# Four transformer layers: cross-attention, each with a different feed-forward block

A Trainium2 kernel in raw Bass, and a series of changes to it. Each change is traced through the code, then its result is given.

A first loop of 16 passes carries two batch elements at a time, as two interleaved generator lanes, through the cross-attentions `L0` to `L3` and the first three feed-forward blocks, and stores the result in `scratch`. A second loop of 8 passes runs four lanes through the last feed-forward block, reading `scratch` and writing `out`. Each of the four compute engines has one semaphore per loop; `done` adds 1 per counted instruction, and `wait` turns a `Mark` into the pass number times the signals per pass, plus the mark's number, plus 1 for the increment that each semaphore gets before its loop. Transfers on the sync queue have their own semaphores (`t.loaded_x`, `t.loaded_c`, `t.stored`), which rise by 16 per transfer. The eight PSUM banks are handed round by `Banks`, whose `take` waits for the last readers, and the marks in `before` hold a pass behind the one ahead of it.

## The inputs

The reference program's inputs, by name, type and shape:

~~~text
x: float32 [32, 128, 256]
ctx_768: float32 [32, 128, 192]
g_xattn: float32 [4]
g_ffn: float32 [4]
L0_xattn_Wq: float32 [256, 256]
L0_xattn_bq: float32 [256]
L0_xattn_Wkv: float32 [512, 192]
L0_xattn_bkv: float32 [512]
L0_xattn_Wo: float32 [256, 256]
L0_xattn_bo: float32 [256]
L0_ffn_w1: float32 [1024, 256]
L0_ffn_conv_w: float32 [1024, 1, 3]
L0_ffn_conv_b: float32 [1024]
L0_ffn_w2: float32 [256, 1024]
L1_xattn_w_q: float32 [256, 1024]
L1_xattn_w_k: float32 [192, 1024]
L1_xattn_w_v: float32 [192, 1024]
L1_xattn_w_out: float32 [1024, 256]
L1_xattn_b_out: float32 [256]
L1_ffn_router_w: float32 [256, 8]
L1_ffn_router_b: float32 [8]
L1_ffn_expert_w: float32 [8, 256, 256]
L1_ffn_expert_b: float32 [8, 256]
L2_xattn_Wq: float32 [256, 256]
L2_xattn_bq: float32 [256]
L2_xattn_Wk: float32 [192, 256]
L2_xattn_bk: float32 [256]
L2_xattn_Wv: float32 [192, 256]
L2_xattn_bv: float32 [256]
L2_xattn_Wo: float32 [256, 256]
L2_xattn_bo: float32 [256]
L2_ffn_n1_w: float32 [256]
L2_ffn_qkv_w: float32 [768, 256]
L2_ffn_o_w: float32 [256, 256]
L2_ffn_n2_w: float32 [256]
L2_ffn_gate_w: float32 [8, 256]
L2_ffn_up_w: float32 [1024, 256]
L2_ffn_down_w: float32 [256, 1024]
L3_xattn_Wq: float32 [256, 256]
L3_xattn_bq: float32 [256]
L3_xattn_Wk: float32 [192, 256]
L3_xattn_bk: float32 [256]
L3_xattn_Wv: float32 [192, 256]
L3_xattn_bv: float32 [256]
L3_xattn_Wo: float32 [256, 256]
L3_xattn_bo: float32 [256]
L3_ffn_qweights: int32 [6, 256, 256]
L3_ffn_scales: float32 [6, 256, 16]
L3_ffn_biases: float32 [6, 256]
L3_ffn_lora_a: float32 [6, 32, 256]
L3_ffn_lora_b: float32 [6, 256, 32]
L3_ffn_ln_gamma: float32 [3, 256]
L3_ffn_ln_beta: float32 [3, 256]
~~~

## The kernel

This version passes the check below. Parts that the changes do not touch are left out, as marked.

~~~python
from contextlib import ExitStack
import numpy as np
import concourse.bass as bass
from concourse import mybir
F32 = mybir.dt.float32
BF16 = mybir.dt.bfloat16
I32 = mybir.dt.int32
ALU = mybir.AluOpType
ACT = mybir.ActivationFunctionType
AX = mybir.AxisListType
B, S, D, C = 32, 128, 256, 192
P = 128
KD = D // P
CC, KC = 96, 2
H = 16
CH = 4
BANK = 512
LANES_A, LANES_B = 2, 4
HID0, HID2, E1 = 1024, 1024, 8
LN_EPS, RMS_EPS = 1e-5, 1e-6
MAGIC = 1.5 * 2.0**23
MASKED = -1e9
GROUP, RANK, BLOCKS = 16, 32, 3
PAIRED = ["L0", "L2", "L3"]
class Mark:
    def __init__(self, engine, number):
        self.engine, self.number = engine, number
class Engine:
    def __init__(self, nc, queue, sem):
        self.nc, self.q, self.sem = nc, queue, sem
        self.count, self.loop, self.per_pass = 0, None, 0
        self.seen = {}
    def enter(self, sem, loop, per_pass):
        self.sem, self.loop, self.per_pass = sem, loop, per_pass
        self.count, self.seen = 0, {}
    def wait_apart(self, *marks):
        self.wait(*marks)
        self.q.sem_inc(self.passed, 1)
    def done(self, instruction):
        self.count += 1
        instruction.then_inc(self.sem, 1)
        return Mark(self, self.count)
    def wait(self, *marks):
        for m in marks:
            if m is None or self.seen.get(m.engine, -1) >= m.number:
                continue
            self.seen[m.engine] = m.number
            e = m.engine
            value = m.number if e.loop is None else e.loop * e.per_pass + m.number + 1
            self.q.wait_ge(e.sem, value)
class Banks:
    def __init__(self, tensor, readers):
        self.tensor = tensor
        self.free = [(n, list(readers)) for n in range(8)]
    def take(self, writer):
        n, readers = self.free.pop(0)
        writer.wait(*readers)
        return n
    def give(self, n, *readers):
        self.free.append((n, list(readers)))
    def view(self, n, width=BANK, rows=P):
        return self.tensor[0:rows, n, 0:width]
def round_robin(lanes):
    lanes = list(lanes)
    started = [lanes.pop(0)]
    step = 0
    while started or lanes:
        for lane in list(started):
            try:
                next(lane)
            except StopIteration:
                started.remove(lane)
        step += 1
        if lanes and step % 3 == 0:
            started.append(lanes.pop(0))
def build(nc, a, out, signals):
    ctx = ExitStack()
    with ctx:
        def sb(name, shape, dt=F32):
            return ctx.enter_context(nc.sbuf_tensor(name, shape, dt))
        def sem(name):
            return ctx.enter_context(nc.semaphore(name))
        scratch = nc.dram_tensor("after_L3_xattn", (B, S, D), F32, kind="Internal").ap()
        psum = ctx.enter_context(nc.psum_tensor("psum", [P, 8, BANK], F32))
        pe = Engine(nc, nc.tensor, sem("pe_setup"))
        dve = Engine(nc, nc.vector, sem("dve_setup"))
        act = Engine(nc, nc.scalar, sem("act_setup"))
        pool = Engine(nc, nc.gpsimd, sem("pool_setup"))
        engines = {"pe": pe, "dve": dve, "act": act, "pool": pool}
        for name, e in engines.items():
            e.passed = sem(name + "_passed")
        loop_sems = {(l, e): sem(f"{e}_{l}") for l in "ab" for e in engines}
        s_load = sem("s_load")
        loaded = [0]
        def load(dst, src):
            nc.sync.dma_start(dst, src).then_inc(s_load, 16)
            loaded[0] += 16
        ident = sb("ident", [P, P])
        ident_bf = sb("ident_bf", [P, P], BF16)
        ones = sb("ones", [P, P])
        parity = sb("parity", [P, 2])
        causal = sb("causal", [P, P])
        minus_half = sb("minus_half", [P, 1])
        gates = sb("gates", [P, 8])
        first_of = sb("first_of", [P, E1])
        magic = sb("magic", [P, 2])
        load(gates[:, 0:4], a["g_xattn"].rearrange("(o n) -> o n", o=1).to_broadcast([P, 4]))
        load(gates[:, 4:8], a["g_ffn"].rearrange("(o n) -> o n", o=1).to_broadcast([P, 4]))
        w = {}
        def matrix(name, src, k, n, rows=P):
            w[name] = sb("w_" + name, [rows, k, n])
            load(w[name][:], src.rearrange("(k p) n -> p k n", k=k))
        def columns(name, src, n):
            w[name] = sb("w_" + name, [P, n])
            load(w[name][:], src)
        setup_ctx = ExitStack()
        def row(name, src, n):
            w[name] = setup_ctx.enter_context(nc.sbuf_tensor("w_" + name, [1, n], F32))
            load(w[name][:], src.rearrange("(o n) -> o n", o=1))
        for l in PAIRED:
            matrix(l + "q", a[l + "_wq"], KD, D)
            matrix(l + "k", a[l + "_wk"], KC, D, CC)
# ... lines 123 to 149 left out
        for l in PAIRED:
            w[l + "bv"] = setup_ctx.enter_context(nc.sbuf_tensor(l + "bv", [P, KD], F32))
# ... lines 152 to 154 left out
        raw = [setup_ctx.enter_context(nc.sbuf_tensor(f"raw{n}", [P, HID0 * KD], F32)) for n in range(2)]
        load(raw[0][:].rearrange("p (k n) -> p k n", k=KD), a["L0_w1"].rearrange("(k p) n -> p k n", p=P))
        load(raw[1][:].rearrange("p (k n) -> p k n", n=D), a["L0_w2"].rearrange("(k p) n -> p k n", p=P))
        norms = setup_ctx.enter_context(nc.sbuf_tensor("norms", [P, 2, KD], F32))
        load(norms[:, 0, :], a["L2s_n1"])
        load(norms[:, 1, :], a["L2s_n2"])
        bvb = setup_ctx.enter_context(nc.sbuf_tensor("bvb", [P, len(PAIRED), KD, P], F32))
        absum = setup_ctx.enter_context(nc.sbuf_tensor("absum", [P, 4], F32))
# ... lines 163 to 195 left out
        def scale(name, by):
            return dve.q.tensor_scalar(w[name][:], w[name][:], by, None, ALU.mult)
# ... lines 198 to 242 left out
        def lane_buffers(n):
            t = Lane()
            def buf(name, shape, dt=F32):
                return lane_ctx.enter_context(nc.sbuf_tensor(f"{name}_{n}", shape, dt))
# ... lines 247 to 269 left out
            t.row_scale = t.brd
            t.loaded_x, t.loaded_c = sem(f"loaded_x_{n}"), sem(f"loaded_c_{n}")
            t.stored = sem(f"stored_{n}")
            return t
        lanes = [lane_buffers(n) for n in range(LANES_A)]
        for t in lanes:
            nc.sync.wait_ge(dve.sem, weights_ready.number)
            nc.sync.dma_start(t.x_in[:], a["x"][t.n]).then_inc(t.loaded_x, 16)
            nc.sync.dma_start(t.ctxT[:], a["ctxT"][t.n].rearrange("(k p) s -> p k s", k=KC)).then_inc(t.loaded_c, 16)
        pe.wait(weights_ready)
        act.wait(weights_ready)
        pool.wait(weights_ready)
        def layernorm(t, src, extra_rms=False):
            m = dve.done(dve.q.bn_stats(t.stats[:], src))
            dve.wait_apart(m)
            m = dve.done(dve.q.bn_aggr(t.mv[:], t.stats[:]))
            dve.wait(m)
            m = dve.done(dve.q.tensor_scalar(t.tiny[:, 0:1], t.mv[:, 1:2], LN_EPS, None, ALU.add))
            pool.wait(m)
            m = pool.done(pool.q.tensor_tensor(t.tiny[:, 1:2], t.tiny[:, 0:1], minus_half[:], ALU.pow))
            dve.wait(m)
            return dve.done(dve.q.tensor_scalar(t.xn[:], src, t.mv[:, 0:1], t.tiny[:, 1:2],
                                                ALU.subtract, ALU.mult))
        def transpose_to(dst, src, chunks, src_ready, evac=None):
            evac = evac or act
            for k0 in range(0, chunks, 4):
# ... lines 296 to 302 left out
                view = psum[:, b, 0:len(ks) * P].rearrange("p (k s) -> p k s", s=P)
                if evac is act:
                    m = act.done(act.q.activation(dst[:, k0:ks[-1] + 1, :], view, ACT.Copy))
                else:
                    m = dve.done(dve.q.tensor_copy(dst[:, k0:ks[-1] + 1, :], view))
                banks.give(b, m)
            return m
        def project_T(wt, src, chunks, rows, ready, outs, b):
            pe.wait(ready)
            for j, n in enumerate(outs):
                for k in range(chunks):
                    last = pe.q.matmul(psum[:, b, j * P:(j + 1) * P], wt[0:rows, k, n * P:(n + 1) * P],
                                       src[0:rows, k, :], start=k == 0, stop=k == chunks - 1)
            return pe.done(last)
        def softmax_chunk(t, c, b, scale, clip, masked, ready):
# ... lines 318 to 332 left out
            return act.done(act.q.activation(flat, flat, ACT.Exp, scale=scale))
        def attention(t, l, x_ready, kv=None, kv_rows=CC, clip=None, masked=False, kv_wait=None):
            wide = l == "L1"
            dh = 64 if wide else 16
            kv = t.ctxT if kv is None else kv
            scale = dh ** -0.5
            vh = t.v[:].rearrange("p h d -> p (h d)")[:, 0:H * (dh + 1)].rearrange("p (h d) -> p h d", h=H)
            v_ones = pool.done(pool.q.memset(vh[:, :, dh:dh + 1], 1.0))
            kv_wait = kv_wait or (lambda: None)
            if wide:
                for half in range(2):
                    for name, src, rows, dst, evac in (("q", t.xnT, P, t.qT, act), ("k", kv, kv_rows, t.kT, dve)):
                        b = banks.take(pe)
                        if name == "k":
                            kv_wait()
                        m = project_T(w[l + name], src, KD, rows, x_ready, range(4 * half, 4 * half + 4), b)
                        evac.wait(m)
                        view = psum[:, b, :].rearrange("p (k s) -> p k s", s=S)
                        dst_ = dst[:, 4 * half:4 * half + 4, :]
                        if evac is act:
                            q_ready = m = act.done(act.q.activation(dst_, view, ACT.Copy))
                        else:
                            k_ready = m = dve.done(dve.q.tensor_copy(dst_, view))
                        banks.give(b, m)
# ... lines 357 to 369 left out
                heads = [[2 * m + r for m in range(4 * g, 4 * g + 4)] for g in range(2) for r in range(2)]
            else:
                b = banks.take(pe)
                m = project_T(w[l + "q"], t.xnT, KD, P, x_ready, range(KD), b)
                act.wait(m)
                for k in range(KD):
                    src = psum[:, b, k * P:(k + 1) * P]
                    if l == "self":
                        q_ready = act.q.activation(t.qT[:, k, :], src, ACT.Copy)
                    else:
                        q_ready = act.q.activation(t.qT[:, k, :], src, ACT.Identity, bias=w[l + "bq"][:, k:k + 1])
                q_ready = act.done(q_ready)
# ... lines 382 to 384 left out
                kv_wait()
                m = project_T(w[l + "k"], kv, KD, kv_rows, x_ready, range(KD), b)
                dve.wait(m)
                for k in range(KD):
                    for par in range(2):
                        src, mask = psum[:, b, k * P:(k + 1) * P], parity[:, par:par + 1]
                        if l == "self":
                            k_ready = dve.q.tensor_scalar(t.kT[:, 2 * k + par, :], src, mask, None, ALU.mult)
                        else:
                            k_ready = dve.q.tensor_scalar(t.kT[:, 2 * k + par, :], src, w[l + "bk"][:, k:k + 1], mask,
                                                          ALU.add, ALU.mult)
# ... lines 396 to 409 left out
            def scores(c):
                b = banks.take(pe)
                pe.wait(q_ready, k_ready)
                if wide:
                    for j, h in enumerate(heads[c]):
                        r = 64 * (h % 2)
                        last = pe.q.matmul(psum[:, b, j * S:(j + 1) * S], t.qT[r:r + 64, h // 2, :],
                                           t.kT[r:r + 64, h // 2, :], start=True, stop=True)
                else:
                    r = 32 * c
                    for k in range(2):
# ... lines 421 to 428 left out
            o3 = t.o[:, 0:H * dh].rearrange("p (h d) -> p h d", h=H)
            whole = None if wide else banks.take(pe)
            eT_free = [None, None]
            pe.wait(v_ready, v_ones)
            for c in range(4):
# ... lines 434 to 437 left out
                m = pe.done(last)
                evac = act if c % 2 == 0 else dve
                evac.wait(m, eT_free[c % 2])
                eT = t.eT[:, c % 2].rearrange("p h s -> p (h s)")
                if evac is act:
                    m = act.done(act.q.activation(eT, psum[:, b, :], ACT.Copy))
                else:
                    m = dve.done(dve.q.tensor_copy(eT, psum[:, b, :]))
                banks.give(b, m)
                yield
                if c + 2 < 4:
                    soft[c + 2] = scores(c + 2)
                    yield
                ob = banks.take(pe) if wide else whole
                pe.wait(m)
                for j, h in enumerate(heads[c]):
                    at = (j if wide else h) * (dh + 1)
                    last = pe.q.matmul(psum[:, ob, at:at + dh + 1], t.eT[:, c % 2, j, :], vh[:, h, :],
                                       start=True, stop=True)
# ... lines 457 to 482 left out
        def cross_attention(t, l, src, src_wait=None, clip=None, kv_wait=None):
            m = layernorm(t, src)
            pool.wait(m)
            x_b = pool.done(pool.q.tensor_tensor(t.x[:], src, out_bias[l][:], ALU.add))
            t.x_in_free = x_b
            xnT_ready = transpose_to(t.xnT, t.xn, KD, m)
            yield
            yield from attention(t, l, xnT_ready, clip=clip, kv_wait=kv_wait)
            dve.wait(t.result_ready, x_b)
            x_ready = dve.done(dve.q.tensor_tensor(t.x[:], psum[:, t.result, 0:D], t.x[:], ALU.add))
            banks.give(t.result, x_ready)
            dve.wait(x_ready)
            t.x_ready = x_ready
            yield
        def quantise(t, src, width, ready, col):
            dve.wait(ready)
            dve.wait(dve.done(dve.q.tensor_reduce(t.tiny[:, col:col + 1], src, AX.X, ALU.max, apply_absolute_value=True)))
        def bitlinear_ffn(t):
# ... lines 501 to 606 left out
            dve.wait(m, sc_ready)
            t.x_ready = dve.done(dve.q.scalar_tensor_tensor(t.x[:], psum[:, b, 0:D], sc, t.x[:], ALU.mult, ALU.add))
            banks.give(b, t.x_ready)
            dve.wait(t.x_ready)
            yield
        def moe_ffn(t):
# ... lines 613 to 660 left out
            dve.wait(m)
            t.x_ready = dve.done(dve.q.tensor_tensor(t.x[:], psum[:, b, 0:D], t.x[:], ALU.add))
            banks.give(b, t.x_ready)
            dve.wait(t.x_ready)
            yield
        def transformer_ffn(t):
# ... lines 667 to 672 left out
            def rms(src, ready):
                act.wait(ready)
                m = act.done(act.q.activation(un[:], src, ACT.Square, accum_out=ms))
                pool.wait_apart(m)
                m = pool.done(pool.q.tensor_scalar(rr, ms, 1.0 / D, RMS_EPS, ALU.mult, ALU.add))
                pool.wait(m)
                m = pool.done(pool.q.tensor_tensor(f1, rr, minus_half[:], ALU.pow))
                dve.wait(m)
                return dve.done(dve.q.tensor_scalar(un[:], src, f1, None, ALU.mult))
            un_ready = rms(u[:], u_ready)
            unT_ready = transpose_to(t.xnT, un, KD, un_ready)
            yield
            yield from attention(t, "self", unT_ready, kv=t.xnT, kv_rows=P, masked=True)
            dve.wait(t.result_ready)
            u_ready = dve.done(dve.q.tensor_tensor(u[:], psum[:, t.result, 0:D], u[:], ALU.add))
            banks.give(t.result, u_ready)
            un_ready = rms(u[:], u_ready)
            dve.wait(u_ready)
            x_u = dve.done(dve.q.scalar_tensor_tensor(t.x[:], u[:], g, t.x[:], ALU.mult, ALU.add))
            unT_ready = transpose_to(t.xnT, un, KD, un_ready)
            yield
            b = banks.take(pe)
            pe.wait(unT_ready)
            for k in range(KD):
                last = pe.q.matmul(psum[:, b, 0:E1], t.xnT[:, k, :], w["gate"][:, k, :], start=k == 0, stop=k == KD - 1)
            m = pe.done(last)
            lg, top, sm = t.tiny[:, 8:16], t.tiny[:, 16:24], t.tiny[:, 6:7]
            dve.wait(m)
            dve.wait(dve.done(dve.q.tensor_reduce(sm, psum[:, b, 0:E1], AX.X, ALU.max)))
            m = dve.done(dve.q.tensor_scalar(lg, psum[:, b, 0:E1], sm, None, ALU.subtract))
            banks.give(b, m)
            act.wait(m)
            m = act.done(act.q.activation(lg, lg, ACT.Exp, accum_out=sm))
            dve.wait_apart(m)
            dve.wait(dve.done(dve.q.max(top, lg)))
            dve.wait(dve.done(dve.q.reciprocal(sm, sm)))
            dve.wait(dve.done(dve.q.tensor_scalar(top[:, 0:2], top[:, 0:2], sm, None, ALU.mult)))
            dve.wait(dve.done(dve.q.tensor_tensor(rr, top[:, 0:1], top[:, 1:2], ALU.add)))
            dve.wait(dve.done(dve.q.tensor_scalar(f1, rr, 1e-9, None, ALU.add)))
            dve.wait(dve.done(dve.q.reciprocal(f2, f1)))
            f_ready = dve.done(dve.q.tensor_scalar(f2, f2, rr, None, ALU.mult))
            yield
            marks = []
            for half in range(2):
                b = banks.take(pe)
                m = project_T(w["up"], t.xnT, KD, P, unT_ready, range(4 * half, 4 * half + 4), b)
                act.wait(m)
                view = psum[:, b, :].rearrange("p (k s) -> p k s", s=S)
                sl = slice(4 * half, 4 * half + 4)
                m = act.done(act.q.activation(t.hid[:, sl, :], view, ACT.Tanh, scale=0.5))
                dve.wait(m)
                m = dve.done(dve.q.scalar_tensor_tensor(t.act[:, sl, :], t.hid[:, sl, :], 1.0, view, ALU.add, ALU.mult))
                banks.give(b, m)
                marks.append(m)
                yield
            b = banks.take(pe)
            for k in range(8):
                pe.wait(marks[k // 4])
                last = pe.q.matmul(psum[:, b, 0:D], t.act[:, k, :], w["down"][:, k, :], start=k == 0, stop=k == 7)
            m = pe.done(last)
            dve.wait(m, f_ready, x_u)
            t.x_ready = dve.done(dve.q.scalar_tensor_tensor(t.x[:], psum[:, b, 0:D], f2, t.x[:], ALU.mult, ALU.add))
            banks.give(b, t.x_ready)
            dve.wait(t.x_ready)
            yield
        for t in lanes:
            t.un = lane_ctx.enter_context(nc.sbuf_tensor(f"un_{t.n}", [P, D], F32))
        for e in range(E1):
            m = pool.q.memset(first_of[:, e:e + 1], float(E1 - e))
        first_ready = pool.done(m)
        dve.wait(first_ready)
        pe.wait(consts_ready, dve_consts)
        act.wait(consts_ready)
        passes_a = B // LANES_A
        for name, e in engines.items():
            e.q.sem_inc(loop_sems["a", name], 1)
        for t in lanes:
            nc.sync.sem_inc(t.stored, 1)
        with nc.Fori(0, passes_a) as i:
            for name, e in engines.items():
                e.enter(loop_sems["a", name], i, signals.get(("a", name), 1))
            before = [Mark(e, 0) for e in engines.values()]
            banks = Banks(psum, before)
            def lane_a(t):
                for e in (dve, pool):
                    e.wait(*before)
                    e.q.wait_ge(t.loaded_x, 16 * i + 16)
                    e.q.wait_ge(t.stored, 16 * i + 1)
                def ctx_loaded():
                    pe.q.wait_ge(t.loaded_c, 16 * i + 16)
                yield from cross_attention(t, "L0", t.x_in[:], kv_wait=ctx_loaded)
                nc.sync.wait_ge(pool.sem, i * pool.per_pass + t.x_in_free.number + 1)
                nc.sync.dma_start(t.x_in[:], a["x"][(i + 1) % passes_a * LANES_A + t.n]).then_inc(t.loaded_x, 16)
                yield from bitlinear_ffn(t)
                yield from cross_attention(t, "L1", t.x[:])
                yield from moe_ffn(t)
                yield from cross_attention(t, "L2", t.x[:], clip=10000.0)
                yield from transformer_ffn(t)
                yield from cross_attention(t, "L3", t.x[:])
                nc.sync.wait_ge(dve.sem, i * dve.per_pass + t.x_ready.number + 1)
                nc.sync.dma_start(scratch[i * LANES_A + t.n], t.x[:]).then_inc(t.stored, 16)
                nc.sync.dma_start(t.ctxT[:], a["ctxT"][(i + 1) % passes_a * LANES_A + t.n]
                                  .rearrange("(k p) s -> p k s", k=KC)).then_inc(t.loaded_c, 16)
            round_robin(lane_a(t) for t in lanes)
            for name, e in engines.items():
                signals["a", name] = e.count
        for t in lanes:
            for q in (nc.sync, nc.vector):
                q.wait_ge(t.loaded_x, 16 * (passes_a + 1))
                q.wait_ge(t.loaded_c, 16 * (passes_a + 1))
                q.wait_ge(t.stored, 16 * passes_a + 1)
        a_done = {name: (loop_sems["a", name], passes_a * signals["a", name] + 1) for name in engines}
        for e in list(engines.values()):
            for s, v in a_done.values():
                e.q.wait_ge(s, v)
        for s, v in a_done.values():
            nc.sync.wait_ge(s, v)
        lane_ctx.close()
        bctx = ExitStack()
        lane_ctx = bctx
        def sb2(name, shape, dt=F32):
            return bctx.enter_context(nc.sbuf_tensor(name, shape, dt))
        NL = 2 * BLOCKS
        s_load_b = sem("s_load_b")
        wl = sb2("wl", [P, NL, KD, D])
        qw = sb2("qw", [P, NL, KD, D], I32)
        sct = sb2("sct", [P, NL, KD, D])
        la = sb2("la", [RANK, NL, D])
        lb = sb2("lb", [RANK, NL, D])
        bias = sb2("bias", [1, NL, D])
        gamma = sb2("gamma", [P, BLOCKS, KD])
        beta = sb2("beta", [P, BLOCKS, KD])
        nb = [0]
        def load_b(dst, src):
            nc.sync.dma_start(dst, src).then_inc(s_load_b, 16)
            nb[0] += 16
        for n in range(NL):
            load_b(qw[:, n], a["L3_q"][n].rearrange("(k p) o -> p k o", p=P))
            for k in range(KD):
                for g in range(P // GROUP):
                    load_b(sct[g * GROUP:(g + 1) * GROUP, n, k, :],
                           a["L3_s"][n, k * (P // GROUP) + g:k * (P // GROUP) + g + 1, :].to_broadcast([GROUP, D]))
        load_b(la[:], a["L3_la"].rearrange("n r d -> r n d"))
        load_b(lb[:], a["L3_lb"].rearrange("n r o -> r n o"))
        load_b(bias[:], a["L3_ffn_biases"].rearrange("(u n) o -> u n o", u=1))
        load_b(gamma[:], a["L3_gamma"])
        load_b(beta[:], a["L3_beta"])
        for e in (pe, dve, act):
            e.q.wait_ge(s_load_b, nb[0])
        setup_b = {name: sem(f"{name}_setup_b") for name in engines}
        for name, e in engines.items():
            e.enter(setup_b[name], None, 0)
        m = dve.done(dve.q.tensor_scalar(wl[:], qw[:], 1.0 / 7.5, -1.0, ALU.mult, ALU.add))
        dve.wait(m)
        base_ready = dve.done(dve.q.tensor_tensor(wl[:], wl[:], sct[:], ALU.mult))
        for n in range(NL):
            for k in range(KD):
                last = pe.q.matmul(psum[:, n, k * D:(k + 1) * D], la[:, n, k * P:(k + 1) * P], lb[:, n, :],
                                   start=True, stop=True)
        m = pe.done(last)
        dve.wait(m, base_ready)
        for n in range(NL):
            flat = wl[:, n].rearrange("p k o -> p (k o)")
            wl_ready = dve.done(dve.q.tensor_tensor(flat, flat, psum[:, n, :], ALU.add))
        lanes_b = []
        for n in range(LANES_B):
            t = Lane()
            t.n = n
            t.x_in = sb2(f"bx_in_{n}", [P, D])
            t.x = sb2(f"bx_{n}", [P, D])
            t.h = sb2(f"bh_{n}", [P, D])
            t.out = sb2(f"bout_{n}", [P, D])
            t.xn = sb2(f"bxn_{n}", [P, D])
            t.hT = sb2(f"bhT_{n}", [P, KD, S])
            t.yT = sb2(f"byT_{n}", [P, KD, S])
            t.stats = sb2(f"bstats_{n}", [P, 6])
            t.mv = sb2(f"bmv_{n}", [P, 2])
            t.tiny = sb2(f"btiny_{n}", [P, 4])
            t.loaded, t.stored = sem(f"b_loaded_{n}"), sem(f"b_stored_{n}")
            nc.sync.dma_start(t.x_in[:], scratch[n]).then_inc(t.loaded, 16)
            lanes_b.append(t)
        pe.wait(wl_ready)
        act.wait(wl_ready)
        pool.wait(wl_ready)
        passes_b = B // LANES_B
        for name, e in engines.items():
            e.q.sem_inc(loop_sems["b", name], 1)
        for t in lanes_b:
            nc.sync.sem_inc(t.stored, 1)
        with nc.Fori(0, passes_b) as i:
            for name, e in engines.items():
                e.enter(loop_sems["b", name], i, signals.get(("b", name), 1))
            before = [Mark(e, 0) for e in engines.values()]
            banks = Banks(psum, before)
            def linear(t, n, srcT, ready):
                b = banks.take(pe)
                pe.wait(ready)
                pe.q.matmul(psum[:, b, 0:D], ones[0:1, :], bias[:, n, :], start=True, stop=False)
                for k in range(KD):
                    last = pe.q.matmul(psum[:, b, 0:D], srcT[:, k, :], wl[:, n, k, :], start=False, stop=k == KD - 1)
                return b, pe.done(last)
            def lane_b(t):
                dve.wait(*before)
                dve.q.wait_ge(t.loaded, 16 * i + 16)
                m = dve.done(dve.q.tensor_copy(t.x[:], t.x_in[:]))
                dve.wait(m)
                xn_free = layernorm(t, t.x_in[:])
                nc.sync.wait_ge(dve.sem, i * dve.per_pass + xn_free.number + 1)
                nc.sync.dma_start(t.x_in[:], scratch[(i + 1) % passes_b * LANES_B + t.n]).then_inc(t.loaded, 16)
                dve.wait(xn_free)
                h_ready = dve.done(dve.q.tensor_copy(t.h[:], t.xn[:]))
                yield
                for blk in range(BLOCKS):
                    hT_ready = transpose_to(t.hT, t.h, KD, h_ready)
                    yield
                    b, y = linear(t, 2 * blk, t.hT, hT_ready)
                    dve.wait(y)
                    m = layernorm(t, psum[:, b, 0:D])
                    banks.give(b, m)
                    yield
                    b = banks.take(pe)
                    pe.wait(m)
                    for k in range(KD):
                        last = pe.q.transpose(psum[:, b, k * P:(k + 1) * P], t.xn[:, k * P:(k + 1) * P], ident[:])
                    m = pe.done(last)
                    act.wait(m)
                    for k in range(KD):
                        m = act.q.activation(t.yT[:, k, :], psum[:, b, k * P:(k + 1) * P], ACT.Gelu,
                                             scale=gamma[:, blk, k:k + 1], bias=beta[:, blk, k:k + 1])
                    m = act.done(m)
                    banks.give(b, m)
                    yield
                    b, y = linear(t, 2 * blk + 1, t.yT, m)
                    dve.wait(y, h_ready)
                    h_ready = dve.done(dve.q.tensor_tensor(t.h[:], psum[:, b, 0:D], t.h[:], ALU.add))
                    banks.give(b, h_ready)
                    yield
                dve.wait(h_ready)
                dve.q.wait_ge(t.stored, 16 * i + 1)
                m = dve.done(dve.q.scalar_tensor_tensor(t.out[:], t.h[:], gf["L3"], t.x[:], ALU.mult, ALU.add))
                nc.sync.wait_ge(dve.sem, i * dve.per_pass + m.number + 1)
                nc.sync.dma_start(out[i * LANES_B + t.n], t.out[:]).then_inc(t.stored, 16)
            round_robin(lane_b(t) for t in lanes_b)
            for name, e in engines.items():
                signals["b", name] = e.count
        for t in lanes_b:
            nc.sync.wait_ge(t.loaded, 16 * (passes_b + 1))
            nc.sync.wait_ge(t.stored, 16 * passes_b + 1)
        bctx.close()
_OUT = (B, S, D)
def program(arrays):
    import concourse.bacc as bacc
    signals = {}
    for final in (False, True):
        nc = bacc.Bacc("TRN2", target_bir_lowering=False, num_devices=1)
        a = {n: nc.dram_tensor("in_" + n, v.shape, mybir.dt.from_np(v.dtype), kind="ExternalInput").ap()
             for n, v in arrays.items()}
        out = nc.dram_tensor("out", _OUT, F32, kind="ExternalOutput").ap()
        build(nc, a, out, signals)
    return nc
def kernel(**inputs):
    from concourse.bass_utils import run_bass_kernel_spmd
    x = {n: np.asarray(v) for n, v in inputs.items()}
    c = np.ascontiguousarray
    arrays = {n: c(x[n]) for n in (
        "x", "g_xattn", "g_ffn", "L1_ffn_router_b", "L1_ffn_expert_b", "L3_ffn_biases")}
    def columns(v):
        v = v.reshape(*v.shape[:-1], -1, P)
        return c(np.moveaxis(v, -1, 0))
    arrays["ctxT"] = c(x["ctx_768"].transpose(0, 2, 1))
    kv = x["L0_xattn_Wkv"].reshape(H, 2, D // H, C)
    bkv = x["L0_xattn_bkv"].reshape(H, 2, D // H)
    arrays["L0_wq"] = c(x["L0_xattn_Wq"].T)
    arrays["L0_bq"] = columns(x["L0_xattn_bq"])
    arrays["L0_wk"], arrays["L0_wv"] = (c(kv[:, n].reshape(D, C).T) for n in range(2))
    arrays["L0_bk"], arrays["L0_bv"] = (columns(bkv[:, n].reshape(D)) for n in range(2))
    arrays["L0_wo"] = c(x["L0_xattn_Wo"].T)
    arrays["L0_bo"] = c(x["L0_xattn_bo"])
    for l in ("L2", "L3"):
        for n in "qkvo":
            arrays[f"{l}_w{n}"] = c(x[f"{l}_xattn_W{n}"])
            arrays[f"{l}_b{n}"] = (c if n == "o" else columns)(x[f"{l}_xattn_b{n}"])
    arrays["L1_wq"], arrays["L1_wk"], arrays["L1_wv"] = (c(x["L1_xattn_w_" + n]) for n in "qkv")
    arrays["L1_wo"], arrays["L1_bo"] = c(x["L1_xattn_w_out"]), c(x["L1_xattn_b_out"])
    arrays["L1_router"] = c(x["L1_ffn_router_w"])
    arrays["L1_experts"] = c(x["L1_ffn_expert_w"].transpose(1, 0, 2).reshape(D, E1 * D))
    arrays["L0_w1"], arrays["L0_w2"] = c(x["L0_ffn_w1"].T), c(x["L0_ffn_w2"].T)
    arrays["L0_convb"] = columns(x["L0_ffn_conv_b"])
    arrays["L2s_n1"], arrays["L2s_n2"] = columns(x["L2_ffn_n1_w"]), columns(x["L2_ffn_n2_w"])
    arrays["L3_gamma"], arrays["L3_beta"] = columns(x["L3_ffn_ln_gamma"]), columns(x["L3_ffn_ln_beta"])
    arrays["L0_conv"] = c(x["L0_ffn_conv_w"][:, 0, :])
    qkv = x["L2_ffn_qkv_w"].reshape(3, D, D)
    for n, name in enumerate("qkv"):
        arrays["L2s_w" + name] = c(qkv[n].T)
    arrays["L2s_wo"] = c(x["L2_ffn_o_w"].T)
    arrays["L2s_gate"], arrays["L2s_up"], arrays["L2s_down"] = (c(x[f"L2_ffn_{n}_w"].T) for n in ("gate", "up", "down"))
    arrays["L3_q"] = c(x["L3_ffn_qweights"].transpose(0, 2, 1))
    arrays["L3_s"] = c(x["L3_ffn_scales"].transpose(0, 2, 1))
    arrays["L3_la"] = c(x["L3_ffn_lora_a"])
    arrays["L3_lb"] = c(x["L3_ffn_lora_b"].transpose(0, 2, 1))
    nc = program(arrays)
    r = run_bass_kernel_spmd(nc, [{"in_" + n: v for n, v in arrays.items()}], core_ids=[0])
    return r.results[0]["out"]
~~~

## The check

Each version is built for the chip and then run in the instruction-level simulator with its race detector on. The run must end, and the outputs must be finite and agree with the reference within bounds. A version can fail by a data race (a PSUM bank conflict among them), a semaphore race, a deadlock, NaN or inf, wrong values, a read of memory that it has not written, or a refusal by the build. The simulator fills memory that was never written with NaN and refuses most reads of bytes that still belong to an earlier tile.

## Change 1, to the kernel above

~~~diff
--- before.py
+++ after.py
@@ -46,7 +46,7 @@
                 continue
             self.seen[m.engine] = m.number
             e = m.engine
-            value = m.number if e.loop is None else e.loop * e.per_pass + m.number + 1
+            value = m.number if e.loop is None else e.loop * e.per_pass + m.number
             self.q.wait_ge(e.sem, value)
 class Banks:
     def __init__(self, tensor, readers):
~~~

In `Engine.wait`, the value waited for inside a loop becomes `e.loop * e.per_pass + m.number`, one lower than before, while the loops' starting `sem_inc` calls stay. Two things are to be checked: whether a wait on a `Mark` inside a loop is met only once that mark's own instruction has finished, and whether the `before` marks hold a pass until every engine's previous pass has ended.

Each loop semaphore starts at 1, through `e.q.sem_inc(loop_sems["a", name], 1)`, and each counted instruction adds 1. Instruction number k of the first pass therefore brings the count to k + 1, while the wait now asks for k. In `layernorm`, lane 0's `bn_stats` is the first instruction that DVE counts. Its mark is 1, `dve.wait_apart(m)` asks `dve.sem` for 1, and that value stands there before `bn_stats` has run. `bn_aggr` may then read `t.stats` while `bn_stats` is still writing it. The Trainium skill's page "VectorE: DVE Perf Modes" states that the drain between two Vector instructions does not make such a read safe, and that a semaphore between them does.

The `before` marks have number 0. When the earlier passes have ended, a count is 1 + loop × per_pass, and only loop × per_pass is asked for, so the last instruction of each engine may still be running. That second fault needs a second pass; the race on `t.stats` comes in the first.

Verdict: it fails with a data race.

Result: the version failed with a data race.

~~~text
RaceCondition: Single-core race (core 0)
READ(stats_0) without proper synchronization with prior op WRITE(stats_0) which is DVE instruction #45, but this READ is only synchronized with DVE instructions through #44.
Prior Instruction I-297 : DVE BNStats wait:S[stored_0]>=R[DVE_tmp_274] out=[dt.float32@stats_0_set:[[6, 128], [1, 6]]] in=[dt.float32@x_in_0_set:[[256, 128], [1, 256]]]  update:S[dve_a]++1
Current Instruction I-302 : DVE BNStatsAggregate out=[dt.float32@mv_0_set:[[2, 128], [1, 2]]] in=[dt.float32@stats_0_set:[[6, 128], [1, 6]]]  update:S[dve_a]++1
~~~

## Change 2, to the kernel above

~~~diff
--- before.py
+++ after.py
@@ -757,7 +757,7 @@
                 for e in (dve, pool):
                     e.wait(*before)
                     e.q.wait_ge(t.loaded_x, 16 * i + 16)
-                    e.q.wait_ge(t.stored, 16 * i + 1)
+                    e.q.wait_ge(t.stored, 16 * i)
                 def ctx_loaded():
                     pe.q.wait_ge(t.loaded_c, 16 * i + 16)
                 yield from cross_attention(t, "L0", t.x_in[:], kv_wait=ctx_loaded)
~~~

In `lane_a`, the wait of `dve` and `pool` on `t.stored` at the start of a pass is lowered from `16 * i + 1` to `16 * i`. Two things are to be checked: whether the value `16 * i` is reached only when all of the previous store to `scratch` has landed, and whether that store's read of `t.x` is ordered before `pool` writes `t.x` again.

`nc.sync.sem_inc(t.stored, 1)` puts 1 on the semaphore before the loop, and each pass's store of `t.x[:]` to `scratch` adds 16, so i finished stores give 16i + 1. In pass 1 the wait asks for 16, which is 1 + 15. The store moves 128 rows and is split over 16 DMA engines. The Trainium skill's page "DMA: Bandwidth & Descriptors" states that each engine posts its own +1 once its share has landed, and that only the full 16 means that everything has. The wait can pass with one engine's share outstanding.

Behind that wait `pool` runs `pool.q.tensor_tensor(t.x[:], src, out_bias[l][:], ALU.add)`, which overwrites `t.x`. `e.wait(*before)` covers the four compute engines and no transfer. `t.loaded_x` counts a reload that was queued ahead of the store, so it says nothing about the store. The ordering rests on `t.stored`, which is met part-way through the store, and Pool may overwrite rows that are still being read.

Verdict: it fails with a semaphore race.

Result: the version failed with a semaphore race.

~~~text
SemaphoreRace: Pool (I-320) waits for semaphore $119 stored_0 >= 16, which can be met part-way through SP (I-3815) (incremented it to 17): on hardware the wait may pass before all of it has landed.
~~~

## Change 3, to the kernel above

~~~diff
--- before.py
+++ after.py
@@ -780,8 +780,8 @@
             for q in (nc.sync, nc.vector):
                 q.wait_ge(t.loaded_x, 16 * (passes_a + 1))
                 q.wait_ge(t.loaded_c, 16 * (passes_a + 1))
-                q.wait_ge(t.stored, 16 * passes_a + 1)
-        a_done = {name: (loop_sems["a", name], passes_a * signals["a", name] + 1) for name in engines}
+                q.wait_ge(t.stored, 16 * passes_a)
+        a_done = {name: (loop_sems["a", name], passes_a * signals["a", name]) for name in engines}
         for e in list(engines.values()):
             for s, v in a_done.values():
                 e.q.wait_ge(s, v)
~~~

After the first loop, the awaited values for `t.stored` and for the engines' semaphores in `a_done` each drop by one, while the starting increments stay. Two things are to be checked: whether every engine's last instruction on the lane buffers is ordered before their memory is reused after `lane_ctx.close()`, and whether all stores to `scratch` have landed before `t.x_in` is loaded from it.

The first writers of the reused bytes are the `load_b` transfers on the sync queue; PE, DVE and ACT wait for `s_load_b`, and Pool for `wl_ready` behind them. Lane 1 joins three rounds after lane 0, so its `x_ready` in `L3` is DVE's last counted instruction. It follows `dve.wait(t.result_ready, x_b)`, hence the finished attention result and the work that made it. Before lane 1's last store, sync waits for `i * dve.per_pass + t.x_ready.number + 1`, the full DVE count. The instruction that `a_done` now leaves open on an engine has finished by the time sync passes that wait.

`t.stored` ends at 1 + 16 × 16 = 257, and 256 is asked for. Ahead of that, the same queues wait for `t.loaded_c` at 16 × 17 = 272, every `ctxT` load in full. The last of these is queued behind the last store, and 96 and 128 partitions both use all 16 DMA engines. By the Trainium skill's DMA page, an engine's semaphore write lands only after every earlier write of that engine, so the store has landed.

Verdict: it passes the check.

Result: the version passed the check.

## Change 4, on top of change 3

~~~diff
--- before.py
+++ after.py
@@ -46,7 +46,7 @@
                 continue
             self.seen[m.engine] = m.number
             e = m.engine
-            value = m.number if e.loop is None else e.loop * e.per_pass + m.number + 1
+            value = m.number if e.loop is None else e.loop * e.per_pass + m.number
             self.q.wait_ge(e.sem, value)
 class Banks:
     def __init__(self, tensor, readers):
@@ -744,10 +744,6 @@
         pe.wait(consts_ready, dve_consts)
         act.wait(consts_ready)
         passes_a = B // LANES_A
-        for name, e in engines.items():
-            e.q.sem_inc(loop_sems["a", name], 1)
-        for t in lanes:
-            nc.sync.sem_inc(t.stored, 1)
         with nc.Fori(0, passes_a) as i:
             for name, e in engines.items():
                 e.enter(loop_sems["a", name], i, signals.get(("a", name), 1))
@@ -757,11 +753,11 @@
                 for e in (dve, pool):
                     e.wait(*before)
                     e.q.wait_ge(t.loaded_x, 16 * i + 16)
-                    e.q.wait_ge(t.stored, 16 * i + 1)
+                    e.q.wait_ge(t.stored, 16 * i)
                 def ctx_loaded():
                     pe.q.wait_ge(t.loaded_c, 16 * i + 16)
                 yield from cross_attention(t, "L0", t.x_in[:], kv_wait=ctx_loaded)
-                nc.sync.wait_ge(pool.sem, i * pool.per_pass + t.x_in_free.number + 1)
+                nc.sync.wait_ge(pool.sem, i * pool.per_pass + t.x_in_free.number)
                 nc.sync.dma_start(t.x_in[:], a["x"][(i + 1) % passes_a * LANES_A + t.n]).then_inc(t.loaded_x, 16)
                 yield from bitlinear_ffn(t)
                 yield from cross_attention(t, "L1", t.x[:])
@@ -769,7 +765,7 @@
                 yield from cross_attention(t, "L2", t.x[:], clip=10000.0)
                 yield from transformer_ffn(t)
                 yield from cross_attention(t, "L3", t.x[:])
-                nc.sync.wait_ge(dve.sem, i * dve.per_pass + t.x_ready.number + 1)
+                nc.sync.wait_ge(dve.sem, i * dve.per_pass + t.x_ready.number)
                 nc.sync.dma_start(scratch[i * LANES_A + t.n], t.x[:]).then_inc(t.stored, 16)
                 nc.sync.dma_start(t.ctxT[:], a["ctxT"][(i + 1) % passes_a * LANES_A + t.n]
                                   .rearrange("(k p) s -> p k s", k=KC)).then_inc(t.loaded_c, 16)
@@ -855,10 +851,6 @@
         act.wait(wl_ready)
         pool.wait(wl_ready)
         passes_b = B // LANES_B
-        for name, e in engines.items():
-            e.q.sem_inc(loop_sems["b", name], 1)
-        for t in lanes_b:
-            nc.sync.sem_inc(t.stored, 1)
         with nc.Fori(0, passes_b) as i:
             for name, e in engines.items():
                 e.enter(loop_sems["b", name], i, signals.get(("b", name), 1))
@@ -877,7 +869,7 @@
                 m = dve.done(dve.q.tensor_copy(t.x[:], t.x_in[:]))
                 dve.wait(m)
                 xn_free = layernorm(t, t.x_in[:])
-                nc.sync.wait_ge(dve.sem, i * dve.per_pass + xn_free.number + 1)
+                nc.sync.wait_ge(dve.sem, i * dve.per_pass + xn_free.number)
                 nc.sync.dma_start(t.x_in[:], scratch[(i + 1) % passes_b * LANES_B + t.n]).then_inc(t.loaded, 16)
                 dve.wait(xn_free)
                 h_ready = dve.done(dve.q.tensor_copy(t.h[:], t.xn[:]))
@@ -908,16 +900,16 @@
                     banks.give(b, h_ready)
                     yield
                 dve.wait(h_ready)
-                dve.q.wait_ge(t.stored, 16 * i + 1)
+                dve.q.wait_ge(t.stored, 16 * i)
                 m = dve.done(dve.q.scalar_tensor_tensor(t.out[:], t.h[:], gf["L3"], t.x[:], ALU.mult, ALU.add))
-                nc.sync.wait_ge(dve.sem, i * dve.per_pass + m.number + 1)
+                nc.sync.wait_ge(dve.sem, i * dve.per_pass + m.number)
                 nc.sync.dma_start(out[i * LANES_B + t.n], t.out[:]).then_inc(t.stored, 16)
             round_robin(lane_b(t) for t in lanes_b)
             for name, e in engines.items():
                 signals["b", name] = e.count
         for t in lanes_b:
             nc.sync.wait_ge(t.loaded, 16 * (passes_b + 1))
-            nc.sync.wait_ge(t.stored, 16 * passes_b + 1)
+            nc.sync.wait_ge(t.stored, 16 * passes_b)
         bctx.close()
 _OUT = (B, S, D)
 def program(arrays):
~~~

The starting increments of `loop_sems` and `t.stored` are removed from both loops, and the waits shown inside and after them lose their `+ 1`. Two things are to be checked: whether every remaining wait on these semaphores counts from zero as they now do, and whether the first pass, whose `before` and `t.stored` waits are for zero, is ordered after the set-up work by other waits.

With no starting increment, instruction number k of a pass brings its semaphore to loop × per_pass + k, which is the value that `Engine.wait` now forms: `bn_stats` in pass 0 is number 1 and is awaited at 1. The sync waits on `pool.sem` and `dve.sem` drop the same 1. Pass i asks `t.stored` for 16i, exactly i whole stores. After the loops 16 × 16 = 256 and 16 × 8 = 128 are full sums, and `a_done`, 16 times `signals`, is now the full count.

In pass 0 of the first loop `before` and `t.stored` ask for 0. Set-up is held by `pe.wait(weights_ready)` and its like on ACT and Pool, by `pe.wait(consts_ready, dve_consts)` and by `dve.wait(first_ready)`. DVE and Pool also need `t.loaded_x` at 16, from a load that sync issues after its own wait for `weights_ready`. In the second loop PE, ACT and Pool wait for `wl_ready`, DVE's last read of the set-up banks, and DVE waits for `t.loaded`. `t.out` has no earlier store to respect.

Verdict: it passes the check.

Result: the version passed the check.

## Change 5, on top of change 4

~~~diff
--- before.py
+++ after.py
@@ -46,7 +46,7 @@
                 continue
             self.seen[m.engine] = m.number
             e = m.engine
-            value = m.number if e.loop is None else e.loop * e.per_pass + m.number
+            value = m.number if e.loop is None else e.loop * e.per_pass + m.number + 1
             self.q.wait_ge(e.sem, value)
 class Banks:
     def __init__(self, tensor, readers):
~~~

In `Engine.wait`, the value waited for inside a loop becomes `e.loop * e.per_pass + m.number + 1`, while `loop_sems` still start without an increment. Two things are to be checked: whether the `before` marks' waits can be met in the first pass, and whether a wait by `dve` on its own `bn_stats` in `layernorm` can be met by instructions issued ahead of it.

In the version it starts from, the loop semaphores begin at 0 and each counted instruction adds 1. The `before` marks have number 0, so in pass 0 they now ask every engine's semaphore for 0 + 0 + 1 = 1. `Banks(psum, before)` makes them the readers of all eight banks, and `take` runs `writer.wait(*readers)`. PE writes only into banks, so it waits for its own count to reach 1 ahead of the first matmul that could raise it from 0. `engines` lists `pe` first, so DVE and Pool stop in `e.wait(*before)` on that same count. ACT's first copy in `transpose_to` needs PE's mark 1, now a value of 2, and sync needs Pool's second instruction, `x_b`. Nothing can move.

`layernorm` holds a second fault. `bn_stats` is number 1, its wait asks for 2, and only `bn_stats` lies ahead of it, so DVE would wait for itself. `e.wait(*before)` stands earlier on DVE, so that wait is never reached.

Verdict: it deadlocks.

Result: the version deadlocked.

~~~text
DeadlockException: Deadlock detected!
simulate(): machine quiescent with 6 timeline(s) still parked — deadlock:
  Core 0: PE waits for an instruction of its own.
  The program has branches, so an instruction said to be still to come may never run.
  Core 0: PE is stuck at I-5021 (FusedRegOps): pe_a (Sem108) is 0 and must be >= 1. PE I-349 (Matmult, kernel.py:300) would add 1, but comes 5 instructions after this wait, on the same engine; 231 more instructions would add to it.
  Core 0: DVE is stuck at I-5011 (FusedRegOps): pe_a (Sem108) is 0 and must be >= 1. PE I-349 (Matmult, kernel.py:300) would add 1, but comes 5 instructions after I-5021, where PE is stuck; 231 more instructions would add to it.
[cut]
~~~

## Change 6, on top of change 4

~~~diff
--- before.py
+++ after.py
@@ -753,7 +753,7 @@
                 for e in (dve, pool):
                     e.wait(*before)
                     e.q.wait_ge(t.loaded_x, 16 * i + 16)
-                    e.q.wait_ge(t.stored, 16 * i)
+                    e.q.wait_ge(t.stored, 16 * i + 1)
                 def ctx_loaded():
                     pe.q.wait_ge(t.loaded_c, 16 * i + 16)
                 yield from cross_attention(t, "L0", t.x_in[:], kv_wait=ctx_loaded)
~~~

In `lane_a`, the wait of `dve` and `pool` on `t.stored` is raised from `16 * i` to `16 * i + 1`, with no starting increment of `t.stored`. Two things are to be checked: whether `t.stored` can reach 1 in the first pass before that pass's store to `scratch`, and whether in later passes the value can be reached by stores of earlier passes alone.

In the version it starts from, `t.stored` begins at 0 and is raised by 16 by the store to `scratch` at the end of `lane_a`. In pass 0 DVE and Pool ask for 16 × 0 + 1 = 1 before lane 0's first instruction. On the sync queue that store stands behind lane 0's wait for `i * pool.per_pass + t.x_in_free.number`. `t.x_in_free` is `x_b`, Pool's second counted instruction, the first being the `ALU.pow` in `layernorm`, so sync asks for 2.

Pool's count is 0 and neither instruction can run until `t.stored` is 1. Sync does not pass its wait until Pool's count is 2, so the store is never issued and `t.stored` stays 0. The circle is closed. DVE's `bn_stats` waits on the same semaphore, so PE and ACT get no input.

A later pass would stop in the same way: i earlier stores give exactly 16i, and 16i + 1 needs an increment from the store of pass i, which sync issues only after DVE's `x_ready`. Pass 0 already holds the kernel.

Verdict: it deadlocks.

Result: the version deadlocked.

~~~text
DeadlockException: Deadlock detected!
simulate(): machine quiescent with 11 timeline(s) still parked — deadlock:
  Core 0: PL waits for SP, SP waits for PL.
  The program has branches, so an instruction said to be still to come may never run.
  Core 0: PL is stuck at I-302 (RegisterAlu, just before kernel.py:289): stored_0 (Sem119) is 0 and must be >= 1. SP I-3789 (DMACopy, kernel.py:769) would add 16, but comes 7 instructions after I-4980, where SP is stuck.
  Core 0: SP is stuck at I-4980 (FusedRegOps, just before kernel.py:761): pool_a (Sem111) is 0 and must be >= 2. PL I-304 (TensorTensor, kernel.py:289) would add 1, but comes 1 instruction after I-302, where PL is stuck; 39 more instructions would add to it.
[cut]
~~~

## Change 7, on top of change 4

~~~diff
--- before.py
+++ after.py
@@ -757,7 +757,7 @@
                 def ctx_loaded():
                     pe.q.wait_ge(t.loaded_c, 16 * i + 16)
                 yield from cross_attention(t, "L0", t.x_in[:], kv_wait=ctx_loaded)
-                nc.sync.wait_ge(pool.sem, i * pool.per_pass + t.x_in_free.number)
+                nc.sync.wait_ge(pool.sem, i * pool.per_pass + t.x_in_free.number + 1)
                 nc.sync.dma_start(t.x_in[:], a["x"][(i + 1) % passes_a * LANES_A + t.n]).then_inc(t.loaded_x, 16)
                 yield from bitlinear_ffn(t)
                 yield from cross_attention(t, "L1", t.x[:])
~~~

In `lane_a`, the sync queue's wait on `pool.sem` before the reload of `t.x_in` is raised by one, to `t.x_in_free.number + 1`. Two things are to be checked: whether the pool instruction that brings the count there can finish without any transfer queued behind this wait, and whether that count implies that all reads of `t.x_in` in this pass have finished.

In pass 0 lane 0 runs alone for three rounds. Pool counts the `ALU.pow` of `layernorm` as 1 and `x_b` as 2, and the next is `v_ones`, the `memset` that opens `attention`, as 3; sync now asks for 3. For lane 1 the extra count comes no further along than its own `v_ones`, which follows its `x_b` in the same pass. Behind the wait sync holds the reload of `t.x_in`, the store and the reload of `t.ctxT`, which bring `t.loaded_x` and `t.loaded_c` to 16i + 32 and `t.stored` to 16i + 16. Pass i asks for 16i + 16, 16i + 16 and 16i, all supplied earlier, so Pool gets there without them.

`t.x_in` is read by `bn_stats`, by the `tensor_scalar` that writes `t.xn`, and by `x_b`. `pool.wait(m)` puts `x_b` after that `tensor_scalar`, which itself follows `bn_stats` through its waits. The semaphore passes `t.x_in_free.number` on its way to one more, so every read is over before the reload is issued.

Verdict: it passes the check.

Result: the version passed the check.
